# A change to a kernel

A Trainium2 kernel in raw Bass. Each change is traced through the code before it is run; then its result is given, and at the end why.

## The inputs

From the reference program:

~~~python
kernel_name = 'mk_audio_tower_d1_tok_audfeat2048_r4_1ef639'
~~~

The reference program's inputs, by name, type and shape:

~~~text
x: float32 [64, 375, 64]
L0_tok_W: float32 [1024, 512]
L0_tok_b: float32 [512]
L0_tok_g1: float32 [1024]
L0_tok_b1: float32 [1024]
L0_tok_g2: float32 [512]
L0_tok_b2: float32 [512]
L0_attn_W_in: float32 [1024, 512]
L0_attn_W_out: float32 [512, 1024]
L0_attn_A_theta: float32 [2, 512, 16]
L0_attn_B_real: float32 [2, 512, 16]
L0_attn_B_imag: float32 [2, 512, 16]
L0_attn_C_real: float32 [2, 512, 16]
L0_attn_C_imag: float32 [2, 512, 16]
L0_attn_norm_w: float32 [512]
L0_ffn_w_cls: float32 [64, 512]
L0_ffn_bias: float32 [64]
L0_ffn_w_gate_up: float32 [32, 512, 512]
L0_ffn_w_down: float32 [32, 256, 512]
~~~

## The kernel

This version passes the check below. Parts that the changes do not touch are left out, as marked.

~~~python
from contextlib import ExitStack
import concourse.bass as bass
from concourse import mybir
F32 = mybir.dt.float32
F32R = mybir.dt.float32r
BF16 = mybir.dt.bfloat16
F16 = mybir.dt.float16
I32 = mybir.dt.int32
U32 = mybir.dt.uint32
ALU = mybir.AluOpType
ACT = mybir.ActivationFunctionType
AX = mybir.AxisListType
P = 128
PI = 3.1415925
class Step:
    def __init__(self, i, off, unroll):
        self.i, self.off, self.unroll = i, off, unroll
    def __add__(self, k):
        return Step(self.i, self.off + k, self.unroll)
    @property
    def n(self):
        return self.off if isinstance(self.i, int) else self.i * self.unroll + self.off
    def slot(self, ring):
        return self.off % ring
    def turn(self, ring):
        here = self.off // ring
        return here if isinstance(self.i, int) else self.i * (self.unroll // ring) + here
# ... lines 28 to 30 left out
class Links:
    def __init__(self, eng, sem, before):
        self.eng, self.sem, self.before, self.n = eng, sem, before, 0
# ... lines 34 to 39 left out
    def chain(self, instruction):
        self.after(self(instruction))
def audio_tower(nc, x, W, b, g1, b1, g2, b2, W_in, W_out, A_theta, B_real, B_imag, C_real, C_imag,
                norm_w, w_cls, route_bias, w_gate_up, w_down, out):
    BATCH, TIME, FEAT = x.shape
    DIN, D = W.shape
    TIN = DIN // FEAT
    NPATCH = TIME // TIN
    T = BATCH * NPATCH
    R = P
    TILES = -(-T // R)
    RLAST = T - (TILES - 1) * R
    KX = DIN // P
    KD = D // P
    NS = W_in.shape[0]
    KS = NS // P
    DS = A_theta.shape[2]
    NE2 = w_cls.shape[0]
    E = w_gate_up.shape[0]
    I = w_down.shape[1]
# ... lines 60 to 65 left out
    EG = P // HI
    GROUPS = E // EG
    SCALE = 1.5
    ROW = D + E
    RING = 8
    WRING = 4
    x_rows = x[:, 0:NPATCH * TIN, :].rearrange("b (n t) f -> b n (t f)", t=TIN)
# ... lines 73 to 77 left out
    with ctx:
        def sb(name, shape, dt=F32):
            return ctx.enter_context(nc.sbuf_tensor(name, shape, dt))
        def sem(name):
            return ctx.enter_context(nc.semaphore(name))
        bank = [ctx.enter_context(nc.psum_tensor(f"bank{i}", [P, 512], F32)) for i in range(8)]
        p_xT = [bank[0], bank[1]]
        p_tok, p_xnT, p_attn, p_xfT, p_logits, p_table = bank[2:8]
        p_pos = p_logits[:, NE2:NE2 + E]
        p_woT = [p_logits, p_table]
        p_m = [p_attn, p_xfT]
        p_gu, p_xeT, p_y, p_actT = [bank[0], bank[1]], [bank[2], bank[3]], [bank[4], bank[6]], [bank[5], bank[7]]
        ident = sb("ident", [P, P])
        before = sb("before", [P, P], BF16)
# ... lines 92 to 100 left out
        w_hi, w_lo = sb("w_hi", [P, KX, D], F32R), sb("w_lo", [P, KX, D], F32R)
        g1_col, b1_col = sb("g1_col", [P, KX]), sb("b1_col", [P, KX])
        g2_all, b2_all, nw_all = sb("g2_all", [P, D]), sb("b2_all", [P, D]), sb("nw_all", [P, D])
        b_rows, state_rows = sb("b_rows", [P, D], F32R), sb("state_rows", [P, D], F32R)
        halves = sb("halves", [P, P], F32R)
        rb_all = sb("rb_all", [P, NE2])
        w_clsT = sb("w_clsT", [P, KD, NE2])
        m_hi, m_lo = sb("m_hi", [P, KD, D], F32R), sb("m_lo", [P, KD, D], F32R)
        turns = sb("turns", [P, KS, DS], I32)
        gain = sb("gain", [P, KS])
        rest = sb("rest", [P, KS])
        minus_half = sb("minus_half", [P, 1])
        ring = sb("ring", [P, WRING, (KD + KI) * D])
        wgu = [ring[:, r, 0:KD * D].rearrange("p (k n) -> p k n", k=KD) for r in range(WRING)]
        wdn = [ring[:, r, KD * D:(KD + KI) * D].rearrange("p (k n) -> p k n", k=KI) for r in range(WRING)]
        flat = ring[:, :, :].rearrange("p r n -> p (r n)")
# ... lines 117 to 123 stand in the diff
        ones_f = small[:, 4 * D:4 * D + P]
        theta, s_br, s_bi, s_cr, s_ci, s_t1, s_t2, s_cos, s_sin = (
            small[:, 4 * D + P + n * KS * DS:4 * D + P + (n + 1) * KS * DS].rearrange("p (k s) -> p k s", k=KS) for n in range(9))
        xt = [sb(f"xt{u}", [P, DIN]) for u in range(2)]
        x1 = [sb(f"x1_{u}", [P, DIN]) for u in range(2)]
        xT = [sb(f"xT{u}", [P, KX, R], F32R) for u in range(2)]
# ... lines 130 to 139 left out
        hx = [sb(f"hx{u}", [P, D]) for u in range(2)]
        xnT = [sb(f"xnT{u}", [P, KD, R], F32R) for u in range(2)]
        attn_sq, attn_n = sb("attn_sq", [P, D]), sb("attn_n", [P, D])
        mean_sq = sb("mean_sq", [P, 1])
        h2 = [sb(f"h2_{u}", [P, D]) for u in range(2)]
# ... lines 145 to 150 stand in the diff
        mask = [sb(f"mask{u}", [P, NE2], BF16) for u in range(2)]
        mask_sum = [sb(f"mask_sum{u}", [P, E], BF16) for u in range(2)]
        wsel = sb("wsel", [P, NE2])
# ... lines 154 to 175 left out
        def pieces(tile, k, n, at=0):
# ... lines 177 to 179 left out
        xeT_lo = [pieces(xT_lo[:, :, :], KD, P, u * KD * P) for u in range(2)]
        actT = [pieces(xnT[u][:, :, :], KI, P) for u in range(2)]
        actT_lo = [pieces(xnT_lo[:, :, :], KI, P, u * KI * P) for u in range(2)]
        wgu_hi, wgu_lo = ([pieces(w[:, :, :], KD, D), m[:, :, :]] for w, m in ((w_hi, m_hi), (w_lo, m_lo)))
        wdn_hi, wdn_lo = ([pieces(w[:, :, :], KI, D, (KD + u * KI) * D) for u in range(2)] for w in (w_hi, w_lo))
# ... lines 185 to 191 stand in the diff
        state_loaded, w_in_loaded, w_out_loaded = sem("state_loaded"), sem("w_in_loaded"), sem("w_out_loaded")
        w_cls_loaded = sem("w_cls_loaded")
        h2_stored = [sem(f"h2_stored{u}") for u in range(2)]
# ... lines 195 to 198 left out
        made, consts_made, zeros_made = sem("made"), sem("consts_made"), sem("zeros_made")
        setup_links, angles_ready, sincos_ready = sem("setup_links"), sem("angles_ready"), sem("sincos_ready")
        w_in_scaled, rest_ready, part_links = sem("w_in_scaled"), sem("rest_ready"), sem("part_links")
        w_clsT_done, w_clsT_copied = sem("w_clsT_done"), sem("w_clsT_copied")
        w_outT_done, w_outT_copied = sem("w_outT_done"), sem("w_outT_copied")
        m_done, m_hi_ready, m_lo_ready, state_done, state_ready = sem("m_done"), sem("m_hi_ready"), sem("m_lo_ready"), sem("state_done"), sem("state_ready")
        stats_x_links, x_normed, x_transposed, xT_copied = sem("stats_x_links"), sem("x_normed"), sem("x_transposed"), sem("xT_copied")
        xT_lo_ready, xnT_lo_ready = sem("xT_lo_ready"), sem("xnT_lo_ready")
        tok_done, tok_read, ln_h_links, h_ready, xn_ready = sem("tok_done"), sem("tok_read"), sem("ln_h_links"), sem("h_ready"), sem("xn_ready")
# ... lines 208 to 236 left out
        def tile_steps(eng, body, between=None, lag=LAG):
# ... lines 238 to 262 left out
        def over_steps(eng, body, count, extra=1, finish=None):
            with eng.Fori(0, E // RING) as i:
                with eng.If(i * RING < count + extra):
                    for r in range(RING):
# ... lines 267 to 269 left out
                        stand(eng)
            if finish:
                with eng.If(count > E - 1):
                    finish(Step(0, 2 * E - 1, RING))
        def over_count(eng):
# ... lines 275 to 294 stand in the diff
                last = isinstance(t.i, int) and t.off == TILES - 1
                rows = RLAST if last else R
                sp.wait_ge(ready, t.n + 1)
                sp.dma_start(dram[bass.ds(t.n * R, rows), :], sbuf[t.slot(2)][0:rows, :])\
                    .then_inc(stored[t.slot(2)], 16)
            def load_expert(b, e):
                wait(sp, wgu_lo_ready, (b.n - WRING + 1) * 2)
                wait(sp, wdn_lo_ready, b.n - WRING + 1)
                r = b.slot(WRING)
                sp.dma_start(wgu[r], w_gate_up[bass.ds(e, 1)].rearrange("o (k p) n -> p (o k) n", p=P))\
# ... lines 305 to 323 stand in the diff
            def step(s):
                if s.off >= 2:
                    load_x(s)
                store(h2, acc_d, s + -5, h2_ready, h2_stored)
                if has(s + -6):
# ... lines 329 to 335 stand in the diff
                    load_expert(Step(0, s.off - 4, RING), s.off - 4)
            for s in range(TILES + LAG_IO):
                step(Step(0, s, 2))
            sp.wait_ge(tbl_ready, 1)
            sp.dma_start(tbl_d.rearrange("(g p l) -> p g l", g=GROUPS, l=LO), tbl_part[:, :, :]).then_inc(tbl_stored, 16)
            sp.wait_ge(tbl_stored, 16)
            sp.dma_start(tbl_rows, tbl_d.rearrange("(r s) -> r s", s=P)).then_inc(tbl_loaded, 16)
# ... lines 343 to 348 left out
            sp.wait_ge(list_ready, 1)
            over_steps(sp, lambda b_, j: load_expert(b_, over_expert(sp, j)), over_count(sp), 0)
            sp.wait_ge(all_added, 1)
            sp.dma_start(out_d, acc_d[0:T, :]).then_inc(out_stored, 16)
            sp.wait_ge(out_stored, 16)
        @block.gpsimd
        def _(pool):
# ... lines 356 to 366 left out
            pool.iota(iota_lo[:, :, :, :], pattern=[[0, GROUPS], [1, LO], [0, EG]], base=0, channel_multiplier=0, **fits).then_inc(made, 1)
            pool.iota(iota_hi1[:, :, :, :], pattern=[[0, GROUPS], [0, EG], [1, HI]], base=1, channel_multiplier=0, **fits).then_inc(made, 1)
# ... lines 369 to 374 left out
            pool.memset(ones_f, 1.0).then_inc(made, 1)
            pool.wait_ge(made, 15)
            pool.memset(small[NE2:P, 3 * D:4 * D], 0.0).then_inc(made, 1)
            pool.wait_ge(made, 16)
            pool.iota(over_list[:, 0:1], pattern=[[0, 1]], base=E - 1, channel_multiplier=0)
            pool.memset(zero_row, 0.0).then_inc(zeros_made, 1)
            pool.sem_inc(consts_made, 1)
            def move_numbers(t):
# ... lines 383 to 386 left out
                pool.tensor_scalar(token_id[:, :], token_id[:, :], float(R), None, ALU.add).then_inc(numbers_moved, 1)
            def rstd(t, sem_, ready, variance, eps, with_eps, rs, done, mean=None, minus_mean=None, used=None, one_more=None):
# ... lines 389 to 391 left out
                pool.wait_ge(ready, t.n + 1)
# ... lines 393 to 399 left out
                else:
                    links.chain(power)
                    stand(pool)
                    if one_more is not None:
                        links(pool.tensor_scalar(one_more[0:R, :], rs[0:R, :], 1.0, None, ALU.add))
                    pool.tensor_scalar(minus_mean[0:R, :], mean[0:R, :], rs[0:R, :], -1.0, ALU.mult, ALU.mult).then_inc(done, 1)
# ... lines 406 to 421 stand in the diff
            def gather(b_, rows_of):
                r = b_.slot(RING)
                wait(pool, y_ready, b_.n - RING + 1)
# ... lines 425 to 427 left out
            def add_rows(b_, rows_of, n):
# ... lines 429 to 431 left out
                pool.indirect_dma_start(acc_d, bass.IndirectOffsetOnAxis(ap=rows_of[0:n, :], axis=0),
                                        y[b_.slot(YRING)][0:n, :], None, bounds_check=T + P - 1, oob_is_err=True,
                                        compute_op=ALU.add).then_inc(scattered, 16)
# ... lines 435 to 445 left out
            for u in range(2):
                pool.wait_ge(xf_stored[u], 16 * ((TILES - u + 1) // 2))
                pool.wait_ge(h2_stored[u], 16 * ((TILES - u + 1) // 2))
# ... lines 449 to 452 left out
            count = over_count(pool)
# ... lines 454 to 485 left out
        def _(act_e):
            def copy_xT(t):
                if not has(t):
                    return
                u = t.slot(2)
                act_e.wait_ge(x_transposed, t.n + 1)
                wait(act_e, tok_done, t.n - 1)
                half = KX // 2
                for k in range(2):
                    act_e.copy(xT[u][:, k * half:(k + 1) * half, :],
                               p_xT[k][:, 0:half * R].rearrange("p (k r) -> p k r", r=R)).then_inc(xT_copied, 1)
# ... lines 497 to 514 left out
            def normalise(t, used, ready, out_, in_, rs, nm, done, stored=None):
                if not has(t):
                    return
                act_e.wait_ge(ready, t.n + 1)
                wait(act_e, used, t.n - 1)
                if stored:
                    wait(act_e, stored[t.slot(2)], t.turn(2) * 16)
                act_e.activation(out_, in_, ACT.Identity, bias=nm[0:R, :], scale=rs[0:R, :]).then_inc(done, 1)
            def norm_x(t):
                u = t.slot(2)
                normalise(t, x_transposed, rs_x_ready, x1[u][0:R, :], xt[u][0:R, :], rs_x, nm_x, x_normed)
            def norm_h(t):
# ... lines 527 to 537 left out
            def number_tokens(t):
                if not has(t):
                    return
                u = t.slot(2)
                act_e.wait_ge(hot_ready, t.n + 1)
                wait(act_e, numbers_moved, t.n)
# ... lines 544 to 564 stand in the diff
                act_e.activation(s_sin, s_t2, ACT.Sin).then_inc(sincos_ready, 1)
# ... lines 566 to 586 stand in the diff
                act_e.wait_ge(wgu_loaded[w], b_.turn(WRING) * 16 + 16)
                wait(act_e, gu_done, b_.n - 1)
                for k in range(2):
                    act_e.copy(wgu_hi[u][:, k * half:(k + 1) * half, :], wgu[w][:, k * half:(k + 1) * half, :]).then_inc(wgu_hi_ready, 1)
            def split_down(b_):
                u, w = b_.slot(2), b_.slot(WRING)
                act_e.wait_ge(wdn_loaded[w], b_.turn(WRING) * 16 + 16)
                wait(act_e, down_done, b_.n - 1)
                act_e.copy(wdn_hi[u], wdn[w]).then_inc(wdn_hi_ready, 1)
            def copy_xeT(b_):
# ... lines 597 to 599 left out
                act_e.copy(xeT[u], p_xeT[u][:, :].rearrange("p (k s) -> p k s", k=KD)).then_inc(xeT_copied, 1)
# ... lines 601 to 610 left out
            def weigh(b_, e):
# ... lines 612 to 614 left out
                act_e.activation(y[b_.slot(YRING)], p_y[u][:, :], ACT.Copy, scale=xe[b_.slot(RING)][:, bass.ds(e + D, 1)]).then_inc(y_ready, 1)
            act_e.wait_ge(tok_done, TILES)
            act_e.wait_ge(attn_done, TILES)
# ... lines 618 to 621 left out
            count = over_count(act_e)
# ... lines 623 to 649 left out
        def _(dve):
            def stats_x(t):
                if not has(t):
                    return
# ... lines 654 to 660 stand in the diff
                if not has(t):
                    return
                dve.wait_ge(stats_x_links, t.n * 2 + 2)
                wait(dve, rs_x_ready, t.n)
                stand(dve)
                dve.bn_aggr(mv_x[0:R, :], st_x[0:R, :, :].rearrange("p a b -> p (a b)")).then_inc(var_x_ready, 1)
            def low_x(t, k):
                if not has(t):
                    return
                dve.wait_ge(xT_copied, t.n * 2 + k + 1)
                wait(dve, tok_done, t.n)
                half = KX // 2
                dve.tensor_tensor(xT_lo[:, k * half:(k + 1) * half, :], p_xT[k][:, 0:half * R].rearrange("p (k r) -> p k r", r=R),
                                  xT[t.slot(2)][:, k * half:(k + 1) * half, :], ALU.subtract).then_inc(xT_lo_ready, 1)
            def low_xn(t):
# ... lines 676 to 679 left out
                dve.tensor_tensor(xnT_lo[:, :, :], p_xnT[:, 0:KD * R].rearrange("p (k r) -> p k r", r=R),
                                  xnT[t.slot(2)][:, :, :], ALU.subtract).then_inc(xnT_lo_ready, 1)
            class NormH:
                def __init__(self, t):
                    self.t, self.u, self.links = t, t.slot(2), Links(dve, ln_h_links, t.n * 2)
                def stats(self):
                    dve.wait_ge(tok_done, self.t.n + 1)
                    self.links(dve.bn_stats(st_t[0:R, :], p_tok[0:R, :]))
                def aggregate(self):
                    self.links.after(1)
                    stand(dve)
                    dve.bn_aggr(mv_t[0:R, :], st_t[0:R, :]).then_inc(var_t_ready, 1)
                def centre(self):
                    dve.wait_ge(var_t_ready, self.t.n + 1)
                    dve.scalar_tensor_tensor(hc[0:R, :], p_tok[0:R, :], mv_t[0:R, 0:1], g2_all[0:R, :], ALU.subtract, ALU.mult).then_inc(tok_read, 1)
                def scale(self):
                    dve.wait_ge(rs_t_ready, self.t.n + 1)
                    dve.wait_ge(tok_read, self.t.n + 1)
                    wait(dve, hx_ready, self.t.n - 1)
                    dve.scalar_tensor_tensor(h[self.u][0:R, :], hc[0:R, :], rs_t[0:R, :], b2_all[0:R, :], ALU.mult, ALU.add).then_inc(h_ready, 1)
                def stats_of_h(self):
                    dve.wait_ge(h_ready, self.t.n + 1)
                    wait(dve, var_h_ready, self.t.n)
                    self.links(dve.bn_stats(st_h[0:R, :], h[self.u][0:R, :]))
                def aggregate_h(self):
                    self.links.after(2)
                    wait(dve, rs_h_ready, self.t.n)
                    stand(dve)
                    dve.bn_aggr(mv_h[0:R, :], st_h[0:R, :]).then_inc(var_h_ready, 1)
            class NormO:
                def __init__(self, t):
                    self.t, self.u, self.links = t, t.slot(2), Links(dve, ln_o_links, t.n)
                def scale(self):
                    dve.wait_ge(rs_a_ready, self.t.n + 1)
                    wait(dve, h2_ready, self.t.n)
                    dve.scalar_tensor_tensor(attn_n[0:R, :], p_attn[0:R, :], rs_a[0:R, :], nw_all[0:R, :], ALU.mult, ALU.mult).then_inc(attn_read, 1)
                def add(self):
# ... lines 717 to 721 left out
                def stats(self):
                    dve.wait_ge(h2_ready, self.t.n + 1)
                    wait(dve, var_o_ready, self.t.n)
                    self.links(dve.bn_stats(st_o[0:R, :], h2[self.u][0:R, :]))
                def aggregate(self):
                    self.links.after(1)
                    wait(dve, rs_o_ready, self.t.n)
                    stand(dve)
                    dve.bn_aggr(mv_o[0:R, :], st_o[0:R, :]).then_inc(var_o_ready, 1)
            class Route:
# ... lines 732 to 778 left out
                def write(self):
                    self.links.after(11)
                    wait(dve, xf_stored[self.u], self.t.turn(2) * 16)
                    dve.tensor_scalar(xf[self.u][0:R, D:ROW], wsel[0:R, 0:E], wfac[0:R, :], SCALE, ALU.mult, ALU.mult).then_inc(wts_ready, 1)
            class Slots:
# ... lines 784 to 800 left out
                def hot_low(self):
                    self.links.after(4)
                    wait(dve, table_done, self.t.n - 1)
                    wait(dve, id_ready, self.t.n - 1)
                    self.hot(hot_lo, iota_lo, lo, 2, [R, GROUPS, LO, EG])
# ... lines 806 to 820 stand in the diff
                    route.invert()
                    route.bias()
                if norm_o:
                    norm_o.add()
                if route:
                    route.best()
                if route:
                    route.strike()
# ... lines 829 to 836 stand in the diff
                    route.invert_total()
                if norm_o:
                    norm_o.stats()
                if norm_h:
                    norm_h.aggregate()
# ... lines 842 to 861 left out
                if norm_h:
                    norm_h.stats_of_h()
                if route:
                    slots.hot_low()
                if norm_h:
# ... lines 867 to 917 stand in the diff
                links.chain(dve.scalar_tensor_tensor(s_t1, s_cos, 0.0, s_t1, ALU.mult, ALU.add))
                links.chain(dve.tensor_tensor(s_t2, s_t2, s_cr, ALU.mult))
# ... lines 920 to 940 stand in the diff
            links.chain(dve.tensor_scalar(many[:, :], p_tok[0:1, 0:E], float(FEW), None, ALU.is_gt))
            links.chain(dve.tensor_scalar(over[:, :], p_tok[0:1, 0:E], float(P), None, ALU.is_gt))
            links.chain(dve.tensor_tensor_scan(over_sum[:, :], ones_e[:, :], over[:, :], 0.0, ALU.mult, ALU.add))
            links.chain(dve.tensor_tensor(over_rank[:, :], over_sum[:, :], over[:, :], ALU.mult))
            links.chain(dve.tensor_copy(over_list[:, E + RING + 1:E + RING + 2], over_sum[:, E - 1:E]))
            dve.wait_ge(table_done, TILES)
            links.chain(dve.tensor_tensor(tmp_tbl.rearrange("p (a e) -> p a e", e=EG), p_table[:, :].rearrange("p (a e) -> p a e", e=EG),
                                    same_expert[:, :].unsqueeze(1).to_broadcast([P, GROUPS * LO, EG]), ALU.mult))
            dve.tensor_reduce(tbl_part[:, :, :], tmp_tbl.rearrange("p (g l e) -> p g l e", g=GROUPS, e=EG),
                              AX.X, ALU.add).then_inc(tbl_ready, 1)
# ... lines 951 to 959 left out
            dve.scalar_tensor_tensor(slot_row[:, :], p_logits[:, 0:E * HALVES], -1.0, unused, ALU.add, ALU.add).then_inc(slots_ready, 1)
            dve.sem_inc(list_ready, 1)
            def gate_times_up(b_):
# ... lines 963 to 965 left out
                dve.tensor_tensor(act[u], silu[u], p_gu[u][:, I:2 * I], ALU.mult).then_inc(act_ready, 1)
            def low_gate_up(b_, k):
                u, w, half = b_.slot(2), b_.slot(WRING), slice(k * KD // 2, (k + 1) * KD // 2)
                dve.wait_ge(wgu_hi_ready, b_.n * 2 + k + 1)
                dve.tensor_tensor(wgu_lo[u][:, half, :], wgu[w][:, half, :], wgu_hi[u][:, half, :], ALU.subtract).then_inc(wgu_lo_ready, 1)
            def low_down(b_):
                u, w = b_.slot(2), b_.slot(WRING)
                dve.wait_ge(wdn_hi_ready, b_.n + 1)
                dve.tensor_tensor(wdn_lo[u], wdn[w], wdn_hi[u], ALU.subtract).then_inc(wdn_lo_ready, 1)
# ... lines 975 to 982 left out
            first = Step(0, 0, RING)
# ... lines 984 to 986 left out
            count = over_count(dve)
# ... lines 988 to 1009 left out
        def _(pe):
            def transpose_x(t):
# ... lines 1012 to 1017 left out
                for k in range(KX):
                    last = pe.transpose(p_xT[k // half][:, (k % half) * R:(k % half + 1) * R],
                                        x1[t.slot(2)][0:R, k:DIN:KX], ident[0:R, 0:R])
                last.then_inc(x_transposed, 1)
            def transpose_d(t, ready, source, psum, copied, done):
                if not has(t):
                    return
                pe.wait_ge(ready, t.n + 1)
                for each in copied:
                    wait(pe, each, t.n)
                for k in range(KD):
                    last = pe.transpose(psum[:, k * R:(k + 1) * R], source[t.slot(2)][0:R, k * P:(k + 1) * P], ident[0:R, 0:R])
                last.then_inc(done, 1)
            def embed(t, first, last_):
# ... lines 1032 to 1034 left out
                for n in range(first, last_):
# ... lines 1036 to 1039 left out
                    if start_up and part < 2:
                        pe.wait_ge((w_hi_ready, w_lo_ready)[part], k + 1)
# ... lines 1042 to 1045 left out
            def add_bias(t):
                if not has(t):
                    return
                pe.matmul(p_tok[:, :], halves[:, :], b_rows[:, :], start=False, stop=True).then_inc(tok_done, 1)
            def mix(t):
                if not has(t):
                    return
                u = t.slot(2)
                pe.wait_ge(xnT_copied, t.n + 1)
# ... lines 1055 to 1060 stand in the diff
                        pe.wait_ge(xnT_lo_ready, t.n + 1)
                    for k in range(KD):
                        last = pe.matmul(p_attn[:, :], (xnT_lo if part == 2 else xnT[u])[:, k, :], (m_lo if part == 1 else m_hi)[:, k, :],
                                         start=False, stop=(part == 2 and k == KD - 1))
                last.then_inc(attn_done, 1)
            def logits(t):
# ... lines 1067 to 1070 left out
                for k in range(KD):
                    last = pe.matmul(p_logits[0:R, 0:NE2], xfT[t.slot(2)][:, k, :], w_clsT[:, k, :], start=(k == 0), stop=(k == KD - 1))
                last.then_inc(logits_done, 1)
            def positions(t):
                if not has(t):
                    return
                first = isinstance(t.i, int) and t.off == 0
                pe.wait_ge(mask_ready, t.n + 1)
                last = pe.matmul(p_pos[0:R, :], before[0:R, 0:R], mask[t.slot(2)][0:R, 0:E], start=True, stop=first)
                if not first:
                    last = pe.matmul(p_pos[0:R, :], ones[0:R, 0:R], mask_sum[1 - t.slot(2)][0:R, :], start=False, stop=True)
                last.then_inc(pos_done, 1)
            def table(t):
# ... lines 1084 to 1086 left out
                rows, u = RLAST if final else R, t.slot(2)
                pe.wait_ge(id_ready, t.n + 1)
                for g in range(GROUPS):
                    last = pe.matmul(p_table[:, g * P:(g + 1) * P], hot_hi[u][0:rows, g, :, :].rearrange("p l e -> p (l e)"),
                                     id_lo[u][0:rows, g, :, :].rearrange("p l e -> p (l e)"),
                                     start=False, stop=final, skip_group_check=True)
                last.then_inc(table_done, 1)
            def step(s):
                embed(s, 0, KX)
                if has(s + -4):
                    pe.wait_ge(pos_read, (s + -4).n + 1)
                logits(s + -3)
                embed(s, KX, 3 * KX)
                if not (isinstance(s.i, int) and s.off == 0):
                    add_bias(s)
                transpose_d(s + -1, xn_ready, xn, p_xnT, (xnT_copied, xnT_lo_ready), xn_transposed)
                transpose_x(s + 1)
                positions(s + -3)
                table(s + -4)
                mix(s + -1)
                transpose_d(s + -2, xf_ready, xf, p_xfT, (xfT_copied,), xf_transposed)
            def set_up():
                pe.wait_ge(w_cls_loaded, 16)
                for k in range(KD):
                    last = pe.transpose(p_logits[:, k * NE2:(k + 1) * NE2], w_cls_sb[:, k * P:(k + 1) * P], ident[0:NE2, 0:NE2])
                last.then_inc(w_clsT_done, 1)
                pe.wait_ge(w_out_loaded, 16)
                for k in range(KS):
                    if k == 0:
                        pe.wait_ge(w_clsT_copied, 1)
                    if k >= 2:
                        pe.wait_ge(w_outT_copied, k - 1)
# ... lines 1119 to 1144 stand in the diff
            last_u = (TILES - 1) % 2
            pe.matmul(p_tok[0:32, 0:E], ones[0:R, 0:32], mask_sum[1 - last_u][0:R, :], start=True, stop=False)
            pe.matmul(p_tok[0:32, 0:E], ones[0:RLAST, 0:32], mask[last_u][0:RLAST, 0:E], start=False, stop=True).then_inc(count_done, 1)
            pe.wait_ge(tbl_loaded, 16)
            pe.transpose(p_logits[:, 0:E * HALVES], tbl_rows, ident[0:E * HALVES, 0:E * HALVES]).then_inc(tbl_transposed, 1)
            def transpose_xe(b_):
                u, r = b_.slot(2), b_.slot(RING)
                pe.wait_ge(gathered[r], b_.turn(RING) * 16 + 16)
                wait(pe, xeT_lo_ready, b_.n - 1)
                for k in range(KD):
                    last = pe.transpose(p_xeT[u][:, k * P:(k + 1) * P], xe[r][:, k * P:(k + 1) * P], ident[:, :])
                last.then_inc(xe_transposed, 1)
            def gate_up(b_):
# ... lines 1158 to 1160 left out
                for part in range(3):
                    if part == 1:
                        pe.wait_ge(xeT_lo_ready, b_.n + 1)
                    for k in range(KD):
                        if part == 0 and k % (KD // 2) == 0:
                            pe.wait_ge(wgu_hi_ready, b_.n * 2 + k // (KD // 2) + 1)
                        if part == 2 and k == 0:
                            pe.wait_ge(wgu_lo_ready, b_.n * 2 + 2)
                        last = pe.matmul(p_gu[u][:, :], (xeT_lo if part == 1 else xeT)[u][:, k, :], (wgu_lo if part == 2 else wgu_hi)[u][:, k, :],
                                         start=(part == 0 and k == 0), stop=(part == 2 and k == KD - 1))
                last.then_inc(gu_done, 1)
            def transpose_act(b_):
# ... lines 1173 to 1175 left out
                for k in range(KI):
                    last = pe.transpose(p_actT[u][:, k * P:(k + 1) * P], act[u][:, k * P:(k + 1) * P], ident[:, :])
                last.then_inc(act_transposed, 1)
            def down(b_):
# ... lines 1180 to 1183 left out
                for part in range(3):
# ... lines 1185 to 1188 left out
                    for k in range(KI):
                        last = pe.matmul(p_y[u][:, :], (actT_lo if part == 1 else actT)[u][:, k, :], (wdn_lo if part == 2 else wdn_hi)[u][:, k, :],
# ... lines 1191 to 1194 left out
            count = over_count(pe)
# ... lines 1196 to 1233 left out
~~~

## The check

Each version is built for the chip and then run in the instruction-level simulator with its race detector on. The run must end, and the outputs must be finite and agree with the reference within bounds. A version can fail by a data race, a semaphore race, a deadlock, NaN or inf, wrong values, a read of memory that it has not written, or a refusal by the build. The simulator fills memory that was never written with NaN and refuses most reads of bytes that still belong to an earlier tile.

## Change 1, to the kernel above

~~~diff
--- before.py
+++ after.py
@@ -117,7 +117,6 @@
         w_in_sb = flat[:, 0:KS * D].rearrange("p (k n) -> p k n", k=KS)
         w_out_sb = flat[:, KS * D:2 * KS * D].rearrange("p (m k) -> p m k", m=KD)
         w_outT = flat[:, 2 * KS * D:3 * KS * D].rearrange("p (k n) -> p k n", k=KS)
-        w_raw = flat[:, 2 * KS * D:(2 * KS + KX) * D].rearrange("p (k n) -> p k n", k=KX)
         small = sb("small", [P, 4 * D + P + 9 * KS * DS])
         b1_part, rest_part, b_all = (small[:, n * D:(n + 1) * D] for n in range(3))
         w_cls_sb = small[0:NE2, 3 * D:4 * D]
@@ -145,6 +144,8 @@
         zero_row = h2[1][:, :]
         xf = [sb(f"xf{u}", [P, ROW]) for u in range(2)]
         xfT = [sb(f"xfT{u}", [P, KD, R]) for u in range(2)]
+        w_raw = [hx[0], hx[1], attn_sq, attn_n] + [z[:, :, :].rearrange("p k r -> p (k r)") for z in xfT] + [z[:, 0:D] for z in xf]
+        w_raw = [z[:, :] for z in w_raw]
         exinv, nmax, ex, exsum = sb("exinv", [P, 1]), sb("nmax", [P, 1]), sb("ex", [P, NE2]), sb("exsum", [P, 1])
         ranked, others = sb("ranked", [P, NE2]), sb("others", [P, NE2])
         top8 = sb("top8", [P, 8])
@@ -185,7 +186,9 @@
         YRING = 4
         y = [z[:, 0:D] for z in (xt[0], xt[1], x1[0], x1[1])]
         x_loaded = [sem(f"x_loaded{u}") for u in range(2)]
-        ln1_loaded, w_tok_loaded, rows_loaded = sem("ln1_loaded"), sem("w_tok_loaded"), sem("rows_loaded")
+        g1_loaded, b1_loaded, rows_loaded = sem("g1_loaded"), sem("b1_loaded"), sem("rows_loaded")
+        PAIRS = KX // 2
+        w_tok_loaded = [sem(f"w_tok_loaded{k}") for k in range(PAIRS)]
         w_hi_ready, w_lo_ready = sem("w_hi_ready"), sem("w_lo_ready")
         halves_ready = sem("halves_ready")
         b1_part_ready, b1_done, b_ready = sem("b1_part_ready"), sem("b1_done"), sem("b_ready")
@@ -275,20 +278,29 @@
             return eng.value_load(over_list[0:1, E + RING + 1:E + RING + 2], min_val=0, max_val=E)
         def over_expert(eng, j):
             return eng.value_load(over_list[0:1, bass.ds(j.n + 1, 1)], min_val=0, max_val=E - 1)
+        PIECES = 12
+        def x_pieces(n):
+            first, rows = n * R, (RLAST if n == TILES - 1 else R)
+            cuts = [0] + [r for r in range(1, rows) if (first + r) % NPATCH == 0] + [rows]
+            pieces = []
+            for a, z in zip(cuts, cuts[1:]):
+                pieces += [(a, min(a + 16, z))] + ([(a + 16, z)] if z - a > 16 else [])
+            while len(pieces) < PIECES:
+                k = max(range(len(pieces)), key=lambda i: pieces[i][1] - pieces[i][0])
+                a, z = pieces[k]
+                pieces[k:k + 1] = [(a, (a + z) // 2), ((a + z) // 2, z)]
+            return pieces
+        def load_pieces(eng, t, first, last):
+            for a, z in x_pieces(t.n)[first:last]:
+                batch, patch = divmod(t.n * R + a, NPATCH)
+                eng.dma_start(xt[t.slot(2)][a:z, :], x_rows[batch:batch + 1, patch:patch + z - a, :]).then_inc(x_loaded[t.slot(2)], 16)
         @block.sync
         def _(sp):
             def load_x(t):
                 if not has(t):
                     return
                 wait(sp, x_normed, t.n - 1)
-                first, rows = t.n * R, (RLAST if t.n == TILES - 1 else R)
-                cuts = [n for n in range(1, rows) if (first + n) % NPATCH == 0]
-                cuts = [cuts[0], cuts[-1]]
-                for a, z in zip([0] + cuts, cuts + [rows]):
-                    batch, patch = divmod(first + a, NPATCH)
-                    batches = max(1, (z - a) // NPATCH)
-                    sp.dma_start(xt[t.slot(2)][a:z, :],
-                                 x_rows[batch:batch + batches, patch:patch + (z - a) // batches, :]).then_inc(x_loaded[t.slot(2)], 16)
+                load_pieces(sp, t, 0, PIECES)
             def store(sbuf, dram, t, ready, stored):
                 if not has(t):
                     return
@@ -305,19 +317,15 @@
                     .then_inc(wgu_loaded[r], 16)
                 sp.dma_start(wdn[r], w_down[bass.ds(e, 1)].rearrange("o (k p) n -> p (o k) n", p=P))\
                     .then_inc(wdn_loaded[r], 16)
-            load_x(Step(0, 0, 2))
-            for column, vector in ((g1_col, g1), (b1_col, b1)):
-                sp.dma_start(column[:, :], vector.rearrange("(p k) -> p k", k=KX)).then_inc(ln1_loaded, 16)
+            load_pieces(sp, Step(0, 0, 2), 0, PIECES // 2)
+            sp.dma_start(g1_col[:, :], g1.rearrange("(p k) -> p k", k=KX)).then_inc(g1_loaded, 16)
             load_x(Step(0, 1, 2))
-            sp.dma_start(w_raw, W.rearrange("(p k) n -> p k n", k=KX)).then_inc(w_tok_loaded, 16)
             for tile, source in ((theta, A_theta), (s_br, B_real), (s_bi, B_imag), (s_cr, C_real), (s_ci, C_imag)):
                 sp.dma_start(tile, source.rearrange("c d s -> (c d) s").rearrange("(p k) s -> p k s", k=KS))\
                     .then_inc(state_loaded, 16)
+            sp.dma_start(b1_col[:, :], b1.rearrange("(p k) -> p k", k=KX)).then_inc(b1_loaded, 16)
             sp.dma_start(w_cls_sb, w_cls).then_inc(w_cls_loaded, 16)
-            sp.dma_start(w_out_sb, W_out.rearrange("(m p) k -> p m k", p=P)).then_inc(w_out_loaded, 16)
-            sp.dma_start(b_all[:, :], b.partition_broadcast(P)).then_inc(rows_loaded, 16)
-            sp.dma_start(w_in_sb, W_in.rearrange("(p k) n -> p k n", k=KS)).then_inc(w_in_loaded, 16)
-            for row, vector in ((g2_all, g2), (b2_all, b2), (nw_all, norm_w), (rb_all, route_bias)):
+            for row, vector in ((b_all, b), (g2_all, g2), (b2_all, b2), (nw_all, norm_w), (rb_all, route_bias)):
                 sp.dma_start(row[:, :], vector.partition_broadcast(P)).then_inc(rows_loaded, 16)
             sp.wait_ge(zeros_made, 1)
             sp.dma_start(acc_d[T:T + P, :], zero_row).then_inc(spare_stored, 16)
@@ -329,7 +337,6 @@
                     sp.wait_ge(xf_ready, (s + -6).n + 1)
                 store(xf, xf_d, s + -6, wts_ready, xf_stored)
                 if s.off == 4:
-                    sp.wait_ge(b1_done, 1)
                     sp.wait_ge(m_done, KD)
                     sp.wait_ge(state_done, 1)
                 if 0 <= s.off - 4 < WRING:
@@ -406,16 +413,12 @@
             def rstd_x(t):
                 rstd(t, x_links, var_x_ready, mv_x[:, 1:2], 1e-6, ve_x, rs_x, rs_x_ready, mv_x[:, 0:1], nm_x, x_normed)
             def step(s):
-                first = isinstance(s.i, int) and s.off == 0
                 rstd(s + -2, a_links, sq_done, mean_sq, 1.1920928955078125e-07, ve_a, rs_a, rs_a_ready)
-                if not first:
-                    rstd_x(s + 2)
+                rstd_x(s + 2)
                 move_numbers(s + -4)
                 rstd(s, t_links, var_t_ready, mv_t[:, 1:2], 1e-6, ve_t, rs_t, rs_t_ready)
                 rstd(s + -2, o_links, var_o_ready, mv_o[:, 1:2], 1e-5, ve_o, rs_o, rs_o_ready, mv_o[:, 0:1], nm_o, xf_ready)
                 rstd(s, h_links, var_h_ready, mv_h[:, 1:2], 1e-5, ve_h, rs_h, rs_h_ready, mv_h[:, 0:1], nm_h, hx_ready, rs1_h)
-                if first:
-                    rstd_x(s + 2)
             rstd_x(Step(0, 0, 2))
             rstd_x(Step(0, 1, 2))
             tile_steps(pool, step)
@@ -544,21 +547,20 @@
                 wait(act_e, table_done, t.n - 1)
                 act_e.activation(id_lo[u][0:R, :, :, :], hot_lo[u][0:R, :, :, :], ACT.Copy, scale=token_id[0:R, :]).then_inc(id_ready, 1)
             def step(s):
-                first = isinstance(s.i, int) and s.off == 0
+                if isinstance(s.i, int) and s.off == 0:
+                    copy_xT(s + 1)
+                    set_up()
+                    return
                 square(s + -2)
                 number_tokens(s + -4)
                 exp(s + -3)
                 norm_h(s + -1)
-                if not first:
-                    norm_x(s + 2)
+                norm_x(s + 2)
                 copy_T(s + -1, xn_transposed, p_xnT, xnT, attn_done, xnT_copied)
                 copy_xT(s + 1)
                 add_hx(s + -1)
                 norm_o(s + -2)
                 copy_T(s + -2, xf_transposed, p_xfT, xfT, logits_done, xfT_copied)
-                if first:
-                    set_up()
-                    norm_x(s + 2)
             def angles():
                 act_e.wait_ge(angles_ready, 1)
                 act_e.activation(s_cos, s_t1, ACT.Sin)
@@ -566,21 +568,33 @@
             def set_up():
                 act_e.wait_ge(w_clsT_done, 1)
                 act_e.copy(w_clsT[:, :, :], p_logits[:, 0:KD * NE2].rearrange("p (k n) -> p k n", k=KD)).then_inc(w_clsT_copied, 1)
-                act_e.wait_ge(b1_part_ready, 1)
                 for k in range(KS):
                     act_e.wait_ge(w_outT_done, k + 1)
                     act_e.copy(w_outT[:, k, :], p_woT[k % 2][:, :]).then_inc(w_outT_copied, 1)
                 angles()
+                act_e.wait_ge(b1_part_ready, 1)
+                norm_x(Step(0, 2, 2))
                 for m in range(KD):
                     act_e.wait_ge(m_done, m + 1)
                     act_e.copy(m_hi[:, m, :], p_m[m % 2][:, :]).then_inc(m_hi_ready, 1)
+            def raise_w(k):
+                act_e.wait_ge(w_tok_loaded[k // 2], 32)
+                act_e.activation(w_hi[:, k, :], w_raw[k], ACT.Copy, scale=g1_col[:, k:k + 1]).then_inc(w_hi_ready, 1)
+            load_pieces(act_e, Step(0, 0, 2), PIECES // 2, PIECES)
+            for k in range(KX):
+                act_e.dma_start(w_raw[k], W.rearrange("(p k) n -> p k n", k=KX)[:, k, :]).then_inc(w_tok_loaded[k // 2], 16)
+            act_e.dma_start(w_out_sb, W_out.rearrange("(m p) k -> p m k", p=P)).then_inc(w_out_loaded, 16)
+            act_e.dma_start(w_in_sb, W_in.rearrange("(p k) n -> p k n", k=KS)).then_inc(w_in_loaded, 16)
+            act_e.wait_ge(g1_loaded, 16)
+            raise_w(0)
+            raise_w(1)
             norm_x(Step(0, 0, 2))
+            for k in range(2, KX // 2 + 1):
+                raise_w(k)
+            copy_xT(Step(0, 0, 2))
+            for k in range(KX // 2 + 1, KX):
+                raise_w(k)
             norm_x(Step(0, 1, 2))
-            copy_xT(Step(0, 0, 2))
-            act_e.wait_ge(ln1_loaded, 32)
-            act_e.wait_ge(w_tok_loaded, 16)
-            for k in range(KX):
-                act_e.activation(w_hi[:, k, :], w_raw[:, k, :], ACT.Copy, scale=g1_col[:, k:k + 1]).then_inc(w_hi_ready, 1)
             tile_steps(act_e, step)
             def split_gate_up(b_):
                 u, w, half = b_.slot(2), b_.slot(WRING), KD // 2
@@ -654,7 +668,7 @@
                 u = t.slot(2)
                 links = Links(dve, stats_x_links, t.n * 2)
                 wait(dve, var_x_ready, t.n)
-                dve.wait_ge(x_loaded[u], (t.turn(2) + 1) * 16 * 3)
+                dve.wait_ge(x_loaded[u], (t.turn(2) + 1) * 16 * PIECES)
                 links(dve.bn_stats(st_x[0:R, 0, :], xt[u][0:R, 0:DIN // 2]))
                 links(dve.bn_stats(st_x[0:R, 1, :], xt[u][0:R, DIN // 2:DIN]))
             def aggr_x(t):
@@ -806,15 +820,15 @@
                 def hot_high(self):
                     self.hot(hot_hi, iota_hi1, hi1, 3, [R, GROUPS, EG, HI]).then_inc(hot_ready, 1)
             def step(s):
-                first = isinstance(s.i, int) and s.off == 0
+                if isinstance(s.i, int) and s.off == 0:
+                    first_step(s)
+                    return
                 norm_h, norm_o = has(s) and NormH(s), has(s + -2) and NormO(s + -2)
                 route, slots = has(s + -3) and Route(s + -3), has(s + -3) and Slots(s + -3)
-                if not first:
-                    stats_x(s + 2)
+                stats_x(s + 2)
                 if route:
                     route.maximum()
-                if not first:
-                    aggr_x(s + 2)
+                aggr_x(s + 2)
                 if norm_o:
                     norm_o.scale()
                 if route:
@@ -829,8 +843,6 @@
                     route.choose()
                     route.weights()
                     route.total()
-                if first:
-                    set_up()
                 if norm_h:
                     norm_h.stats()
                 if route:
@@ -867,51 +879,49 @@
                     norm_h.aggregate_h()
                 if route:
                     slots.hot_high()
-                if first:
-                    set_up_end()
-                    stats_x(s + 2)
-                    aggr_x(s + 2)
-            def weighted_sum(out_, blocks, column, count, ready, before_it):
+            def weighted_sum(out_, blocks, column, ready, before_it):
                 links = Links(dve, part_links, before_it)
-                links.chain(dve.tensor_scalar(out_, blocks[:, 0, :], column[:, 0:1], None, ALU.mult))
-                for k in range(1, count):
-                    last = dve.scalar_tensor_tensor(out_, blocks[:, k, :], column[:, k:k + 1], out_, ALU.mult, ALU.add)
-                    if k < count - 1:
+                links.chain(dve.tensor_scalar(out_, blocks[0], column[:, 0:1], None, ALU.mult))
+                for k in range(1, len(blocks)):
+                    last = dve.scalar_tensor_tensor(out_, blocks[k], column[:, k:k + 1], out_, ALU.mult, ALU.add)
+                    if k < len(blocks) - 1:
                         links.chain(last)
                 last.then_inc(ready, 1)
-            def set_up_end():
-                for m in range(KD):
-                    dve.wait_ge(m_hi_ready, m + 1)
-                    dve.tensor_tensor(m_lo[:, m, :], p_m[m % 2][:, :], m_hi[:, m, :], ALU.subtract).then_inc(m_lo_ready, 1)
-                    if m == 1:
-                        dve.wait_ge(state_done, 1)
-                        dve.tensor_copy(state_rows[:, :], p_xnT[:, :]).then_inc(state_ready, 1)
-                        dve.wait_ge(state_ready, 1)
-                        dve.tensor_tensor(state_rows[P // 2:P, :], p_xnT[P // 2:P, :], state_rows[P // 2:P, :], ALU.subtract).then_inc(state_ready, 1)
-            def set_up():
+            def lower_w(k):
+                dve.wait_ge(w_hi_ready, k + 1)
+                dve.scalar_tensor_tensor(w_lo[:, k, :], w_raw[k], g1_col[:, k:k + 1], w_hi[:, k, :], ALU.mult, ALU.subtract).then_inc(w_lo_ready, 1)
+            def lower_m(m):
+                dve.wait_ge(m_hi_ready, m + 1)
+                dve.tensor_tensor(m_lo[:, m, :], p_m[m % 2][:, :], m_hi[:, m, :], ALU.subtract).then_inc(m_lo_ready, 1)
+            def first_step(s):
                 links = Links(dve, setup_links, 0)
-                dve.wait_ge(state_loaded, 16 * 5)
                 dve.wait_ge(consts_made, 1)
                 links.chain(dve.tensor_scalar(same_i[:, :], same_i[:, :], HI.bit_length() - 1, None, ALU.arith_shift_right))
                 links.chain(dve.tensor_scalar(same_expert[:, :], same_i[:, :], 0.0, None, ALU.is_equal))
+                dve.tensor_scalar(halves[:, :], ones_f, 2.0 / P, None, ALU.mult).then_inc(halves_ready, 1)
+                dve.wait_ge(state_loaded, 16 * 5)
                 links.chain(dve.tensor_tensor(s_br, s_br, s_cr, ALU.mult))
                 links.chain(dve.tensor_tensor(s_bi, s_bi, s_ci, ALU.mult))
                 links.chain(dve.tensor_tensor(s_br, s_br, s_bi, ALU.subtract))
                 links.chain(dve.tensor_reduce(gain[:, :], s_br, AX.X, ALU.add))
+                dve.wait_ge(b1_loaded, 16)
+                weighted_sum(b1_part, w_raw, b1_col, b1_part_ready, 0)
                 dve.wait_ge(w_in_loaded, 16)
                 for k in range(KS):
-                    last = dve.tensor_scalar(w_in_sb[:, k, :], w_in_sb[:, k, :], gain[:, k:k + 1], None, ALU.mult)
-                last.then_inc(w_in_scaled, 1)
+                    dve.tensor_scalar(w_in_sb[:, k, :], w_in_sb[:, k, :], gain[:, k:k + 1], None, ALU.mult).then_inc(w_in_scaled, 1)
+                links.chain(dve.tensor_scalar(turns[:, :, :], theta, 0.5 / PI, None, ALU.mult))
+                links.chain(dve.scalar_tensor_tensor(s_t2, turns[:, :, :], -2 * PI, theta, ALU.mult, ALU.add))
+                links.chain(dve.tensor_scalar(s_t2, s_t2, -PI, PI, ALU.max, ALU.min))
+                links.chain(dve.scalar_tensor_tensor(s_t1, s_t2, -1.0, s_t2, ALU.mult, ALU.max))
+                dve.tensor_scalar(s_t1, s_t1, -1.0, PI / 2, ALU.mult, ALU.add).then_inc(angles_ready, 1)
+                stats_x(s + 2)
+                aggr_x(s + 2)
                 dve.wait_ge(rows_loaded, 16 * 5)
                 dve.wait_ge(b1_done, 1)
                 links.chain(dve.tensor_tensor(b_all, p_xnT[:, :], b_all, ALU.add))
                 links.chain(dve.tensor_copy(b_rows[:, :], b_all))
                 dve.tensor_tensor(b_rows[P // 2:P, :], b_all[P // 2:P, :], b_rows[P // 2:P, :], ALU.subtract).then_inc(b_ready, 1)
-                links.chain(dve.tensor_scalar(turns[:, :, :], theta, 0.5 / PI, None, ALU.mult))
-                links.chain(dve.scalar_tensor_tensor(s_t2, turns[:, :, :], -2 * PI, theta, ALU.mult, ALU.add))
-                links.chain(dve.tensor_scalar(s_t2, s_t2, -PI, PI, ALU.max, ALU.min))
-                links.chain(dve.scalar_tensor_tensor(s_t1, s_t2, -1.0, s_t2, ALU.mult, ALU.max))
-                dve.tensor_scalar(s_t1, s_t1, -1.0, PI / 2, ALU.mult, ALU.add).then_inc(angles_ready, 1)
+                lower_m(0)
                 dve.wait_ge(sincos_ready, 1)
                 links.chain(dve.tensor_scalar(s_t1, s_sin, 0.0, None, ALU.mult))
                 links.chain(dve.scalar_tensor_tensor(s_t2, s_cos, 0.0, s_t1, ALU.mult, ALU.subtract))
@@ -920,21 +930,37 @@
                 links.chain(dve.tensor_tensor(s_t1, s_t1, s_ci, ALU.mult))
                 links.chain(dve.tensor_tensor(s_t2, s_t2, s_t1, ALU.subtract))
                 links.chain(dve.tensor_reduce(rest[:, :], s_t2, AX.X, ALU.add))
+                lower_m(1)
+                norm_h = NormH(s)
+                norm_h.stats()
+                norm_h.aggregate()
+                norm_h.centre()
+                norm_h.scale()
+                norm_h.stats_of_h()
+                norm_h.aggregate_h()
+                low_x(s + 1, 0)
+                low_x(s + 1, 1)
                 dve.wait_ge(w_outT_copied, KS)
-                weighted_sum(rest_part, w_outT, rest, KS, rest_ready, 0 + KX - 1)
+                weighted_sum(rest_part, [w_outT[:, k, :] for k in range(KS)], rest, rest_ready, 0 + KX - 1)
+                lower_m(2)
+                lower_m(3)
+                dve.wait_ge(state_done, 1)
+                dve.tensor_copy(state_rows[:, :], p_xnT[:, :]).then_inc(state_ready, 1)
+                dve.wait_ge(state_ready, 1)
+                dve.tensor_tensor(state_rows[P // 2:P, :], p_xnT[P // 2:P, :], state_rows[P // 2:P, :], ALU.subtract).then_inc(state_ready, 1)
             stats_x(Step(0, 0, 2))
             aggr_x(Step(0, 0, 2))
+            dve.wait_ge(g1_loaded, 16)
+            lower_w(0)
+            lower_w(1)
             stats_x(Step(0, 1, 2))
             aggr_x(Step(0, 1, 2))
+            for k in range(2, KX // 2 + 1):
+                lower_w(k)
             low_x(Step(0, 0, 2), 0)
             low_x(Step(0, 0, 2), 1)
-            dve.wait_ge(ln1_loaded, 32)
-            for k in range(KX):
-                dve.wait_ge(w_hi_ready, k + 1)
-                dve.scalar_tensor_tensor(w_lo[:, k, :], w_raw[:, k, :], g1_col[:, k:k + 1], w_hi[:, k, :], ALU.mult, ALU.subtract).then_inc(w_lo_ready, 1)
-            dve.wait_ge(consts_made, 1)
-            dve.tensor_scalar(halves[:, :], ones_f, 2.0 / P, None, ALU.mult).then_inc(halves_ready, 1)
-            weighted_sum(b1_part, w_raw, b1_col, KX, b1_part_ready, 0)
+            for k in range(KX // 2 + 1, KX):
+                lower_w(k)
             tile_steps(dve, step)
             links = Links(dve, tail_links, 0)
             dve.wait_ge(count_done, 1)
@@ -1055,6 +1081,7 @@
                 wait(pe, attn_read, t.n)
                 if isinstance(t.i, int) and t.off == 0:
                     pe.wait_ge(m_lo_ready, KD)
+                    pe.wait_ge(state_ready, 2)
                 pe.matmul(p_attn[:, :], halves[:, :], state_rows[:, :], start=True, stop=False)
                 for part in range(3):
                     if part == 2:
@@ -1119,26 +1146,27 @@
                     for m in range(KD):
                         last = pe.transpose(p_woT[k % 2][:, m * P:(m + 1) * P], w_out_sb[:, m, k:NS:KS], ident[:, :])
                     last.then_inc(w_outT_done, 1)
-                pe.wait_ge(b1_part_ready, 1)
-                pe.matmul(p_xnT[:, :], ones_f, b1_part, start=True, stop=True).then_inc(b1_done, 1)
-                pe.wait_ge(b_ready, 1)
-                pe.wait_ge(halves_ready, 1)
-                add_bias(Step(0, 0, 2))
                 pe.wait_ge(w_outT_copied, KS)
-                pe.wait_ge(w_in_scaled, 1)
+                pe.wait_ge(zeros_made, 1)
+                pe.matmul(p_table[:, :], zero_row[:, 0:P], zero_row[:, 0:GROUPS * P], start=True, stop=False, skip_group_check=True)
                 for m in range(KD):
                     if m >= 2:
                         pe.wait_ge(m_lo_ready, m - 1)
-                    if m == 2:
-                        pe.wait_ge(rest_ready, 1)
-                        pe.matmul(p_xnT[:, :], ones_f, rest_part, start=True, stop=True).then_inc(state_done, 1)
-                        pe.wait_ge(zeros_made, 1)
-                        pe.matmul(p_table[:, :], zero_row[:, 0:P], zero_row[:, 0:GROUPS * P], start=True, stop=False, skip_group_check=True)
                     for k in range(KS):
+                        if m == 0:
+                            pe.wait_ge(w_in_scaled, k + 1)
                         last = pe.matmul(p_m[m % 2][:, :], w_in_sb[:, k, m * P:(m + 1) * P], w_outT[:, k, :],
                                          start=(k == 0), stop=(k == KS - 1))
                     last.then_inc(m_done, 1)
-                pe.wait_ge(state_ready, 2)
+                    if m == 0:
+                        pe.wait_ge(b1_part_ready, 1)
+                        pe.matmul(p_xnT[:, :], ones_f, b1_part, start=True, stop=True).then_inc(b1_done, 1)
+                    if m == 1:
+                        pe.wait_ge(b_ready, 1)
+                        pe.wait_ge(halves_ready, 1)
+                        add_bias(Step(0, 0, 2))
+                pe.wait_ge(rest_ready, 1)
+                pe.matmul(p_xnT[:, :], ones_f, rest_part, start=True, stop=True).then_inc(state_done, 1)
             pe.wait_ge(consts_made, 1)
             transpose_x(Step(0, 0, 2))
             tile_steps(pe, step, set_up)
~~~

### Trace

1. The diff, hunk by hunk.
 - `w_raw` leaves `flat` (ring) and becomes eight [P, D] views of `hx`, `attn_sq`, `attn_n`, `xfT`, `xf`.
 - `ln1_loaded` splits into `g1_loaded` and `b1_loaded`; `w_tok_loaded` becomes `PAIRS` semaphores.
 - x loads become 12 pieces per tile, tile 0 shared by the SP and ACT queues on `x_loaded[0]`.
 - SP drops its W, w_in and w_out loads and `wait_ge(b1_done, 1)`; `b_all` joins the row loop.
 - Pool calls `rstd_x(s + 2)` first in every step.
 - ACT: step 0 is `copy_xT(s + 1)` and `set_up()`; `b1_part_ready` is waited later; new DMAs; `raise_w`.
 - DVE: `first_step` replaces `set_up`, `set_up_end` and the generic step 0; `lower_w`, `lower_m`; `w_in_scaled` counts per k.
 - PE: `mix` gains `wait_ge(state_ready, 2)`; `set_up` is reordered, with the `state_done` matmul last and its closing `state_ready` wait gone.

2. Sizes. `b_rows` [P, D] goes to `p_tok` [P, 512], so D = 512 and KD = 4. `p_xT[k // half]` holds half*128 columns, so KX = 8 fits two banks. `w_raw` has 4 + 2 + 2 = 8 entries, and `xfT` flattens to 4*128 = 512. The shapes agree and nothing new is allocated in SBUF. Four more semaphores are declared.

3. Are `w_raw` bytes written before each read? `raise_w(k)` waits `w_tok_loaded[k // 2]` at 32, which is both DMAs of the pair; the Trainium skill's DMA page says the full 16 per transfer means its data landed. `lower_w(k)` waits `w_hi_ready` k+1, which ACT raises after that wait. `weighted_sum` follows `lower_w(7)` and `b1_loaded`. Closed by those waits.

4. Can a new owner overwrite `w_raw` while it is being read? ACT's printed `step` first writes `hx`, `attn_sq`, `xfT` and `xf` from step 1 on, after `set_up` has waited `b1_part_ready`. `attn_n` is written by DVE in step 2, behind its own `weighted_sum`, with `b1_done` waited in between. SP's removed `b1_done` wait guarded the ring, where `w_raw` no longer lies; `m_done` 4 and `state_done` still guard w_in, w_out and w_outT. Closed.

5. The x counts. For tile 0, six pieces on SP and six on ACT give 12*16 = 192, and `stats_x(0)` waits 192. Tile 2 increments the same semaphore only after `x_normed` >= 1, which follows that wait; `stats_x(2)` asks 384. Whether `x_pieces` starts with more than 12 pieces depends on NPATCH, 375 // 16 = 23 here, and is not counted out in this step.

6. Does the new start order deadlock? DVE: `stats_x(0)`, `lower_w(0..1)`, `stats_x(1)`, `lower_w(2..4)`, `low_x(0)`, `lower_w(5..7)`. ACT: `raise_w(0..1)`, `norm_x(0)`, `raise_w(2..4)`, `copy_xT(0)`, `raise_w(5..7)`, `norm_x(1)`. Each DVE wait names an ACT item whose own needs come earlier. In `first_step`, `stats_x(2)` needs `x_normed` 1; Pool's `rstd_x(2)` then needs `x_normed` 2 and precedes its `rstd` for tok, matching DVE's order. No cycle.

7. PE's `set_up` against DVE and ACT. m = 0 waits `w_in_scaled` per k, then `b1_part_ready`, and raises `b1_done`. DVE builds `b_rows` and raises `b_ready`; PE has run m = 1 and then adds the bias, so `tok_done` = 1. m = 2 waits `m_lo_ready` 1 and m = 3 waits 2: DVE's `lower_m(0)` and `lower_m(1)` both stand before `norm_h.stats()`. `rest_ready` comes after `low_x(s + 1, ...)`, whose `xT_copied` 4 ACT raised before `set_up`. PE then issues the `rest_part` matmul into `p_xnT`, raising `state_done`. No cycle here either.

8. `part_links`: the first `weighted_sum` chains once for k = 0 and for k = 1..6, which is 7 = KX - 1, the base given to the second. Agrees.

9. `p_xnT` (bank 3) has several users. b1's product is read by DVE before `b_ready`, and PE waits `b_ready` before writing the `rest_part` product. That pair is ordered.
 The second product is read by DVE at the very end of `first_step`: after `wait_ge(state_done, 1)`, `tensor_copy(state_rows[:, :], p_xnT[:, :])`, then the subtract reading `p_xnT[P // 2:P, :]`, each raising `state_ready`.
 PE's next write to the bank is step 1's `transpose_d(s + -1, xn_ready, xn, p_xnT, ...)` for t = 0. What holds it until `state_ready` is 2? The old `set_up` ended with that wait; it now sits inside `mix(0)`, which step 1 calls after `transpose_d`, `transpose_x`, `positions` and `table`.

10. The other waits on that path. `transpose_d(0)` waits `xn_ready` >= 1; its `copied` waits have count t.n = 0, and no earlier tile exists. `xn_ready` comes with `norm_h(0)`, near the top of ACT's step 1 (body partly left out), fed by `rs_h_ready` from Pool, fed by DVE's `aggregate_h`, which stands before `low_x`, `rest_part`, `lower_m(2..3)` and the state copy. ACT gets there after `m_done` 4, which needs `m_lo_ready` only up to 2.

11. Could `embed(1)` or `add_bias(1)` in PE's step 1 supply the order? `embed(1)` needs tile 1's `xT_lo_ready`, raised before the state copy, and `p_tok` freed by `tok_read` 1, earlier still. Some embed lines are left out, but those inputs all precede the copy. `logits(-2)` is skipped. DVE's later signals, such as `var_x_ready` for tile 3, reach ACT's `norm_x`, which follows `norm_h(0)`. No printed line orders DVE's two reads before PE's transposes. The Trainium skill's PSUM page treats a TensorE write and a VectorE read in one bank and quadrant as a collision unless guarded by a semaphore.

12. Weighing. The load split, the aliasing of `w_raw` and the new orders close. The early release of `p_xnT` does not: a PE write and DVE reads of bank 3 are unordered. Usual timing may let DVE finish during 24 matmuls, so values could survive, but a race detector needs an ordering and the printed code gives none. The forecast is a data race on `p_xnT`.

Verdict before the run: it fails with a data race (chance of passing: 8 in 100).

### Result

The version failed with a data race.

~~~text
PsumBankConflict: PSUM bank conflict (core 0): PE WRITE(bank3) and the earlier DVE READ(bank3) both use PSUM bank 3, partitions 0-31, and nothing orders them: the earlier instruction is DVE instruction #78 and engine PE is only synchronized with DVE instructions through #75.
Prior Instruction I-5021 : DVE TensorCopy wait:S[state_done]>=1 out=[dt.float32r@state_rows_set:[[512, 128], [1, 512]]] in=[dt.float32@bank3_set:[[512, 128], [1, 512]]]  update:S[state_ready]++1
Current Instruction I-7150 :  PE Matmult wait:S[xn_ready]>=1 out=[dt.float32@bank3_set:[[512, 128], [1, 128]]] in=[dt.float32@ident_set:[[128, 128], [1, 128]], dt.float32@xn0_set:[[512, 128], [1, 128]]] start_tensor_calc=True stop_tensor_calc=True is_transpose=True tile_size=(128, 128) tile_position=(0, 0) 
~~~

## Trying a fix

Step 9 found it: I-5021 is DVE's `tensor_copy` from `p_xnT`, I-7150 the first matmul of `transpose_d` for tile 0 in bank 3. `state_ready` at 2 must be waited for before that transpose; moving `mix`'s wait there keeps `embed(1)` ahead of it.

~~~diff
--- before.py
+++ after.py
@@ -1082,5 +1082,4 @@
                 if isinstance(t.i, int) and t.off == 0:
                     pe.wait_ge(m_lo_ready, KD)
-                    pe.wait_ge(state_ready, 2)
                 pe.matmul(p_attn[:, :], halves[:, :], state_rows[:, :], start=True, stop=False)
                 for part in range(3):
@@ -1127,4 +1126,6 @@
                 if not (isinstance(s.i, int) and s.off == 0):
                     add_bias(s)
+                if isinstance(s.i, int) and s.off == 1:
+                    pe.wait_ge(state_ready, 2)
                 transpose_d(s + -1, xn_ready, xn, p_xnT, (xnT_copied, xnT_lo_ready), xn_transposed)
                 transpose_x(s + 1)
~~~

Both DVE reads of bank 3 now precede PE's transpose, and `mix(0)` still follows the wait, so `state_rows` stays guarded. A cycle is unlikely: DVE reaches the second `state_ready` with PE signals raised by the end of `set_up`. The remaining risk is a fault that this stop hid, in later steps or in left-out lines around the aliased `w_raw` tiles; the printed waits there appear sufficient. Chance of passing: 87 in 100.

The patched version passed the check.

The run confirms that the wait ahead of `transpose_d` removes the conflict and exposes no second fault in the check; the patched version was not run on a chip. It cures the fault. The overlap of the state copy with `transpose_d(0)` that it ends was the race itself; `transpose_x(2)`, which follows on PE, is held back with it. Dropping `mix`'s wait was not tested alone; the earlier wait covers it.

## Why change 1 failed

The deciding rule, from the message and the PSUM page, is that two engines on one bank and quadrant need an ordering. Before the change, `pe.wait_ge(state_ready, 2)` closed `set_up`, ahead of every step-1 write to `p_xnT`, and so covered both DVE reads.

On a chip (not run), the PSUM page says a TensorE write overlapping a VectorE read in one bank and quadrant raises `PSUM_COLLISION` and mostly corrupts the read; a transpose landing first would also destroy the state product. Harm depends on timing.

The trace in hindsight. Step 9 decided it by asking what holds the step-1 transposes until `state_ready` is 2; step 10 followed `xn_ready` back to a DVE point before the copy.

Step 1 has a slip: "Pool calls `rstd_x(s + 2)` first in every step". Pool's printed `step` calls `rstd(s + -2, a_links, ...)` before it; nothing later in the trace rests on this. Step 6 has another: "Each DVE wait names an ACT item" is too wide, since `stats_x` waits for the DMA count `x_loaded` and `aggr_x` waits for DVE's own `stats_x_links` and, for tile 1, Pool's `rs_x_ready`. These waits close no cycle, as the patched version ran to its end with them. Steps 10 and 11 rested partly on left-out lines (`norm_h`, `embed`); the message settles both, since it shows PE synchronized with DVE only to a point before the copy. Step 5's doubt over `x_pieces` and NPATCH is settled for these inputs by the patched version, which keeps those lines and passed.

To carry over. When a wait is moved from the end of a set-up block to the consumer of the copied data, check which later instruction first overwrites the PSUM bank that the copy reads; the copy must be ordered before that write too, by this wait or by another.
